# Routed expert FFN run two units behind: four hidden-piece buffers, extra PSUM banks, later output and send scheduling, and one reordered store in the attention tail

A Trainium2 kernel in raw Bass, reviewed for correctness before it was run.

## The reference

~~~python
import numpy as np
import jax
import jax.numpy as jnp
def _softmax(x, axis=-1):
    return jax.nn.softmax(x, axis=axis)
def _gelu(x):
    return jax.nn.gelu(x, approximate=True)
def _silu(x):
    return jax.nn.silu(x)
def _sigmoid(x):
    return jax.nn.sigmoid(x)
def _layernorm(x, axis=-1, eps=1e-05):
    m = jnp.mean(x, axis=axis, keepdims=True)
    v = jnp.var(x, axis=axis, keepdims=True)
    return (x - m) / jnp.sqrt(v + eps)
def _scatter_add(tgt, idx, src, axis=0):
    return tgt.at[idx].add(src)
def _segment_sum(src, seg, n):
    return jax.ops.segment_sum(src, seg, n)
kernel_name = 'mk_adj_ffn_d1_adj_r2_8495fe'
def setup_inputs(seed: int=0):
    np.random.seed(seed)
    _w = jnp.asarray
    def _rec_inputs():
        import jax
        import jax.numpy as jnp
        _gk = jax.random.key(seed)
        x = -0.000929 + 1 * jax.random.normal(jax.random.fold_in(_gk, 1), (128, 128, 128), jnp.float32)
        _w = (1.0 + jnp.arange(128, dtype=jnp.float32)) ** (-0.5)
        _w = _w / _w.mean()
        _pij = jnp.clip(0.0625 * _w[:, None] * _w[None, :], 0.0, 1.0)
        _a = jax.random.uniform(jax.random.fold_in(_gk, 2), (128, 128, 128)) < _pij
        _a = jnp.logical_or(_a, jnp.eye(128, dtype=bool))
        _af = _a.astype(jnp.float32)
        adj = _af
        return (x, adj)
    x, adj = _rec_inputs()
    def _L0_gnn_setup():
        import jax, jax.numpy as jnp
        import numpy as np
        B, N = (1, 2048)
        D_IN, D_OUT, H = (128, 128, 8)
        HD = D_OUT // H
        NEG = -9000000000000000.0
        def _xavier(key, shape):
            lim = np.sqrt(6.0 / (shape[0] + shape[1])).astype(np.float32)
            return jax.random.uniform(key, shape, jnp.float32, -lim, lim)
        key = jax.random.key(seed)
        ks = jax.random.split(key, 8)
        x = jax.random.normal(ks[0], (B, N, D_IN), jnp.float32)
        adj = (jax.random.uniform(ks[1], (B, N, N)) < 0.05).astype(jnp.float32)
        idx = jnp.arange(N)
        adj = adj.at[:, idx, idx].set(1.0)
        Wq = _xavier(ks[2], (D_IN, D_OUT))
        bq = jnp.zeros((D_OUT,), jnp.float32)
        Wk = _xavier(ks[3], (D_IN, D_OUT))
        bk = jnp.zeros((D_OUT,), jnp.float32)
        Wv = _xavier(ks[4], (D_IN, D_OUT))
        bv = jnp.zeros((D_OUT,), jnp.float32)
        Wo = _xavier(ks[5], (D_OUT, D_OUT))
        bo = jnp.zeros((D_OUT,), jnp.float32)
        return dict(x=x, adj=adj, Wq=Wq, bq=bq, Wk=Wk, bk=bk, Wv=Wv, bv=bv, Wo=Wo, bo=bo)
    _L0_gnn_all = _L0_gnn_setup()
    _L0_gnn_in = {k: v for k, v in _L0_gnn_all.items() if k in ('Wq', 'bq', 'Wk', 'bk', 'Wv', 'bv', 'Wo', 'bo')}
    del _L0_gnn_all
    def _L0_ffn_setup():
        import jax, jax.numpy as jnp
        import numpy as np
        B, S, D, F, E, K = (8, 1024, 128, 512, 8, 2)
        key = jax.random.key(seed)
        ks = jax.random.split(key, 10)
        s = 0.02
        return {'x': jax.random.normal(ks[0], (B, S, D), dtype=jnp.float32), 'Wr': jax.random.normal(ks[1], (D, E), dtype=jnp.float32) * s, 'W1s': jax.random.normal(ks[2], (D, F), dtype=jnp.float32) * s, 'b1s': jnp.zeros((F,), dtype=jnp.float32), 'W2s': jax.random.normal(ks[3], (F, D), dtype=jnp.float32) * s, 'b2s': jnp.zeros((D,), dtype=jnp.float32), 'W1p': jax.random.normal(ks[4], (E, D, F), dtype=jnp.float32) * s, 'b1p': jnp.zeros((E, F), dtype=jnp.float32), 'W2p': jax.random.normal(ks[5], (E, F, D), dtype=jnp.float32) * s, 'b2p': jnp.zeros((E, D), dtype=jnp.float32)}
    _L0_ffn_all = _L0_ffn_setup()
    _L0_ffn_in = {k: v for k, v in _L0_ffn_all.items() if k in ('Wr', 'W1s', 'b1s', 'W2s', 'b2s', 'W1p', 'b1p', 'W2p', 'b2p')}
    del _L0_ffn_all
    return {'x': x, 'adj': adj, 'L0_gnn_Wq': _L0_gnn_in['Wq'], 'L0_gnn_bq': _L0_gnn_in['bq'], 'L0_gnn_Wk': _L0_gnn_in['Wk'], 'L0_gnn_bk': _L0_gnn_in['bk'], 'L0_gnn_Wv': _L0_gnn_in['Wv'], 'L0_gnn_bv': _L0_gnn_in['bv'], 'L0_gnn_Wo': _L0_gnn_in['Wo'], 'L0_gnn_bo': _L0_gnn_in['bo'], 'L0_ffn_Wr': _L0_ffn_in['Wr'], 'L0_ffn_W1s': _L0_ffn_in['W1s'], 'L0_ffn_b1s': _L0_ffn_in['b1s'], 'L0_ffn_W2s': _L0_ffn_in['W2s'], 'L0_ffn_b2s': _L0_ffn_in['b2s'], 'L0_ffn_W1p': _L0_ffn_in['W1p'], 'L0_ffn_b1p': _L0_ffn_in['b1p'], 'L0_ffn_W2p': _L0_ffn_in['W2p'], 'L0_ffn_b2p': _L0_ffn_in['b2p']}
def reference(x, adj, L0_gnn_Wq, L0_gnn_bq, L0_gnn_Wk, L0_gnn_bk, L0_gnn_Wv, L0_gnn_bv, L0_gnn_Wo, L0_gnn_bo, L0_ffn_Wr, L0_ffn_W1s, L0_ffn_b1s, L0_ffn_W2s, L0_ffn_b2s, L0_ffn_W1p, L0_ffn_b1p, L0_ffn_W2p, L0_ffn_b2p):
    import jax
    import jax.numpy as jnp
    def _L0_gnn_ref(x, adj, Wq, bq, Wk, bk, Wv, bv, Wo, bo):
        import jax, jax.numpy as jnp
        import numpy as np
        B, N = (1, 2048)
        D_IN, D_OUT, H = (128, 128, 8)
        HD = D_OUT // H
        NEG = -9000000000000000.0
        def _xavier(key, shape):
            lim = np.sqrt(6.0 / (shape[0] + shape[1])).astype(np.float32)
            return jax.random.uniform(key, shape, jnp.float32, -lim, lim)
        b, n, _ = x.shape
        def split_heads(t):
            return t.reshape(b, n, H, HD).transpose(0, 2, 1, 3)
        q = split_heads(x @ Wq + bq)
        k = split_heads(x @ Wk + bk)
        v = split_heads(x @ Wv + bv)
        scores = jnp.einsum('bhqd,bhkd->bhqk', q, k) / np.float32(np.sqrt(HD))
        scores = jnp.where(adj[:, None, :, :] > 0, scores, jnp.float32(NEG))
        attn = jax.nn.softmax(scores, axis=-1)
        out = jnp.einsum('bhqk,bhkd->bhqd', attn, v)
        out = out.transpose(0, 2, 1, 3).reshape(b, n, D_OUT)
        return out @ Wo + bo
    def _L0_ffn_ref(x, Wr, W1s, b1s, W2s, b2s, W1p, b1p, W2p, b2p):
        import jax, jax.numpy as jnp
        import numpy as np
        B, S, D, F, E, K = (8, 1024, 128, 512, 8, 2)
        gelu = lambda t: jax.nn.gelu(t, approximate=False)
        shared = gelu(x @ W1s + b1s) @ W2s + b2s
        rw = jax.nn.softmax(x @ Wr, axis=-1)
        topw, topi = jax.lax.top_k(rw, K)
        topw = topw / jnp.sum(topw, axis=-1, keepdims=True)
        mask = jnp.sum(jax.nn.one_hot(topi, E, dtype=topw.dtype) * topw[..., None], axis=-2)
        h = gelu(jnp.einsum('bsd,edf->bsef', x, W1p) + b1p)
        priv = jnp.einsum('bsef,efd->bsed', h, W2p) + b2p
        routed = jnp.einsum('bsed,bse->bsd', priv, mask)
        return shared + routed
    x = x + _L0_gnn_ref(_layernorm(x, axis=-1), adj, L0_gnn_Wq, L0_gnn_bq, L0_gnn_Wk, L0_gnn_bk, L0_gnn_Wv, L0_gnn_bv, L0_gnn_Wo, L0_gnn_bo)
    x = x + _L0_ffn_ref(_layernorm(x, axis=-1), L0_ffn_Wr, L0_ffn_W1s, L0_ffn_b1s, L0_ffn_W2s, L0_ffn_b2s, L0_ffn_W1p, L0_ffn_b1p, L0_ffn_W2p, L0_ffn_b2p)
    return x
_drawn_inputs = setup_inputs
def setup_inputs(seed=0):
    import zlib
    import numpy as np
    out = dict(_drawn_inputs(seed))
    spreads = {'L0_gnn_bq': (0.0, 0.1),
     'L0_gnn_bk': (0.0, 0.8),
     'L0_gnn_bv': (0.0, 0.1),
     'L0_gnn_bo': (0.0, 0.1),
     'L0_ffn_b1s': (0.0, 0.386),
     'L0_ffn_b2s': (0.0, 0.1),
     'L0_ffn_b1p': (0.0, 0.521),
     'L0_ffn_b2p': (0.0, 0.1)}
    factors = {}
    for name, (base, spread) in spreads.items():
        noise = np.random.default_rng([zlib.crc32(name.encode()), seed]).standard_normal(out[name].shape)
        drawn = base * np.exp(spread * noise) if base else spread * noise
        out[name] = jnp.asarray(drawn.astype(out[name].dtype))
    for name, factor in factors.items():
        out[name] = (out[name] * factor).astype(out[name].dtype)
    return out
~~~

## The kernel before

This version passed the check below.

Parts that the change does not touch are left out, as marked.

~~~python
from contextlib import ExitStack
import concourse.bass as bass
from concourse import mybir
ALU = mybir.AluOpType
ACT = mybir.ActivationFunctionType
AX_X = mybir.AxisListType.X
F32 = mybir.dt.float32
U32 = mybir.dt.uint32
I32 = mybir.dt.int32
F16 = mybir.dt.float16
BF16 = mybir.dt.bfloat16
P = 128
NT = 128
GT = 4
NG = NT // GT
H = 8
HD = 16
VW = 2 * HD
HH = H // 2
NEG = -9000000000000000.0
EPS = 1e-5
E = 8
EA = E + 1
FC = 4
F = FC * P
TOP = 2
SHARED = E
UT = GT * P
WHOLE = TOP * NT * P // UT - E
HALF = UT // 2
NU = WHOLE + (TOP * NT * P - WHOLE * UT) // HALF + E
ROW = P + 2
REGION = NT * P + UT
assert REGION % P == 0 and (E - 1) * REGION // P + NT <= 2048
BLANK = E * REGION
SENT = NG - 3
KEPT = NG
SCALE_COLS = (NT + 1) * E
XS = 64.0
WS = 64.0
HS = 16.0
def attention_phase(nc, ctx, d, x_res, x_rows, row_words, logits, rt, row_sent, xT_dram, slots_dram):
    def sb(name, shape, dt=F32):
        return ctx.enter_context(nc.sbuf_tensor(name, shape, dt))
    def ps(name, shape, dt=F32):
        return ctx.enter_context(nc.psum_tensor(name, shape, dt))
    def sem(name):
        return ctx.enter_context(nc.semaphore(name))
    ident = sb("ident", [P, P])
    ident16 = sb("ident16", [P, P], F16)
    identb = sb("identb", [P, P], BF16)
    ones = sb("ones", [P, P])
    wq, wk, wv, wo = (sb(n, [P, P]) for n in ("wq", "wk", "wv", "wo"))
    wr = sb("wr", [P, E])
    wr64 = sb("wr64", [P, E])
    wr16 = sb("wr16", [P, 2, E], F16)
    cols = sb("cols", [P, 3])
    parity = sb("parity", [P, 2])
    eq = sb("eq", [P, GT, E])
    key = sb("key", [P, GT])
    pick = rt.pick
    count = pick[:, :, GT]
# ... lines 63 to 71 left out
    QT = sb("QT", [P, 2, GT * P])
    KT = sb("KT", [P, 2, 2, GT * P])
    V = sb("V", [P, 2, GT, H, VW])
# ... lines 75 to 80 left out
    x16 = sb("x16", [P, GT, 2, P], F16)
    xT = sb("xT", [P, 2, 2, GT * P], F16)
    bn1 = sb("bn1", [P, GT, 6])
    mv1 = sb("mv1", [P, 2, GT, 2])
# ... lines 85 to 94 left out
    S = ps("S", [P, 4, 512])
    PT = ps("PT", [P, HH, P])
    OD = ps("OD", [P, 512])
    ON = ps("ON", [P, 512])
    M0 = ps("M0", [P, 512])
    S_heads = S[:, :, 0:2 * P].rearrange("p r (e k) -> p r e k", e=2)
    RANK = ON[:, H * VW:H * VW + GT * E].rearrange("p (j e) -> p j e", e=E)
# ... lines 102 to 119 left out
    LAST_ROWS = {NG - 2: xnT, NG - 1: QT[:, 1]}
# ... lines 121 to 128 left out
    LAST = {(NG - 2, "aT"): S[:, 0], (NG - 2, "out"): S[:, 1], (NG - 1, "aT"): S[:, 2], (NG - 1, "out"): S[:, 3]}
# ... lines 130 to 152 left out
    NCONST = 13
# ... lines 154 to 157 left out
    def _(sp):
# ... lines 159 to 166 left out
        def load_x(g, q):
            if not isinstance(g, int) or g >= 2:
                sp.wait_ge(x_loaded[q], g // 2 * 16 if isinstance(g, int) else (g - q) * 8)
            sp.dma_start(x_res[:, bass.ds(g * GT, GT), :],
                         d["x"][bass.ds(g * GT, GT)].rearrange("b t c -> t b c")).then_inc(x_loaded[q], 16)
        def load_adj(g, q):
            wait(sp, "mask_ready", g - 1)
            sp.dma_start(adj[:, q], d["adj"][bass.ds(g * GT, GT)].rearrange("b t c -> t b c")).then_inc(adj_loaded[q], 16)
        def store_xT(g, q):
            rows_turned(sp, g)
            sp.dma_start(xT_dram[bass.ds(g, 1)].rearrange("o p a t -> p o a t"),
                         xT[:, q].unsqueeze(1)).then_inc(xT_stored[q], 16)
        def keep_rows(g):
            wait(sp, "split_done", g + 1)
            sp.dma_start(x_rows[:, bass.ds(g * GT, GT), 0:2 * P], rows16(g).rearrange("p j a c -> p j (a c)"))\
                .then_inc(s["rows_kept"], 16)
        def turn_rows(g, q):
            done = last_turned[g] if isinstance(g, int) and g in last_turned else s["x2T_in"]
            for j in range(GT):
                sp.dma_start_transpose(xT[:, q, :, j * P:(j + 1) * P], rows16(g)[:, j].rearrange("p a c -> p (a c)"))\
                    .then_inc(done, 16)
        load_x(0, 0)
# ... lines 189 to 196 left out
        keep_rows(0)
        turn_rows(0, 0)
        with sp.Fori(3, NG // 2 - 1) as r:
            load_adj(2 * r, 0)
            load_x(2 * r + 2, 0)
            store_xT(2 * r - 6, 0)
            keep_rows(2 * r - 5)
            turn_rows(2 * r - 5, 1)
            load_adj(2 * r + 1, 1)
            load_x(2 * r + 3, 1)
            store_xT(2 * r - 5, 1)
            keep_rows(2 * r - 4)
            turn_rows(2 * r - 4, 0)
        load_adj(NG - 2, 0)
        store_xT(NG - 8, 0)
        keep_rows(NG - 7)
        turn_rows(NG - 7, 1)
        load_adj(NG - 1, 1)
        store_xT(NG - 7, 1)
        keep_rows(NG - 6)
        turn_rows(NG - 6, 0)
        for g in range(NG - 6, NG - 2):
            if g + 1 == NG - 2:
                keep_rows(g + 1)
                turn_rows(g + 1, (g + 1) % 2)
                store_xT(g, g % 2)
            else:
                store_xT(g, g % 2)
                keep_rows(g + 1)
                turn_rows(g + 1, (g + 1) % 2)
        keep_rows(NG - 1)
        turn_rows(NG - 1, 1)
        store_xT(NG - 2, 0)
        store_xT(NG - 1, 1)
        sp.wait_ge(s["rows_kept"], 16 * NG)
        sp.wait_ge(xT_stored[0], 16 * NG // 2)
        sp.wait_ge(xT_stored[1], 16 * NG // 2)
    def pair_blocks(eng, step):
        step(-1, 1)
        step(0, 0)
        step(1, 1)
        step(2, 0)
        step(3, 1)
        with eng.Fori(2, NG // 2 - 1) as r:
            step(2 * r, 0)
            step(2 * r + 1, 1)
        step(NG - 2, 0)
        step(NG - 1, 1)
    @nc_block.gpsimd
    def _(pool):
# ... lines 247 to 253 left out
        def norm1(g, q):
# ... lines 255 to 261 left out
            pool.tensor_tensor(xn[:], xg, mv1[:, q, :, 0:1].to_broadcast([P, GT, P]),
                               ALU.subtract).then_inc(s["xc1_done"], 1)
            wait(pool, "rs1_done", g + 1)
            wait(pool, "xc1_done", g + 1)
# ... lines 266 to 268 left out
            wait(pool, "xn_ready", g + 1)
            if isinstance(g, int) and g == 0:
                pool.wait_ge(prep, 11)
            pool.tensor_tensor(xg, xg, out_bias[:].unsqueeze(1).to_broadcast([P, GT, P]),
                               ALU.add).then_inc(s["bias_added"], 1)
        def split(g):
# ... lines 275 to 279 left out
            pool.tensor_tensor(xc2[:], x_res[:, bass.ds(g * GT, GT), :], mv2[:, :, 0:1].to_broadcast([P, GT, P]),
                               ALU.subtract).then_inc(s["xc2_done"], 1)
            wait(pool, "rs2_done", g + 1)
            wait(pool, "xc2_done", g + 1)
# ... lines 284 to 296 left out
            wait(pool, "xs2_done", g + 1)
            pool.tensor_copy(rows[:, :, 0], xc2[:]).then_inc(s["hi_done"], 1)
            wait(pool, "hi_done", g + 1)
            pool.tensor_tensor(rows[:, :, 1], xc2[:], rows[:, :, 0], ALU.subtract).then_inc(s["split_done"], 1)
        def mask(g, q):
            pool.wait_ge(adj_loaded[q], (g // 2 + 1) * 16)
# ... lines 303 to 338 left out
    def _(dve):
# ... lines 340 to 347 left out
        dve.wait_ge(prep, 9)
        dve.tensor_tensor(wr16[:, 1], wr64[:], wr16[:, 0], ALU.subtract).then_inc(prep, 1)
        dve.wait_ge(ids_set, 1)
        dve.tensor_scalar(phase, distance, E - 1, None, ALU.bitwise_and).then_inc(scan_steps, 1)
# ... lines 352 to 363 left out
        def stats1(g, q):
            set_up(dve, g)
            dve.wait_ge(x_loaded[q], (g // 2 + 1) * 16 if isinstance(g, int) else (g - q) * 8 + 16)
            wait(dve, "xn_ready", g - 1)
            wait(dve, "aggr1", g)
# ... lines 369 to 378 left out
        def keep_K(g, q):
            wait(dve, "k_ps", g + 1)
            dve.tensor_scalar(KT[:, q, 0], M0[:, :], parity[:, 0:1], kb[:, 0:1], ALU.mult, ALU.add).then_inc(s["k_even"], 1)
        def residual(g, bank=M0):
            wait(dve, "out_ps", g + 1)
            wait(dve, "bias_added", g + 1)
            xg = x_res[:, bass.ds(g * GT, GT), :]
            dve.tensor_tensor(xg, bank[:, :].rearrange("p (j c) -> p j c", j=GT), xg, ALU.add).then_inc(s["x2_done"], 1)
        def stats2(g):
            set_up(dve, g)
# ... lines 389 to 409 left out
        def softmax_shift(t, b):
# ... lines 411 to 415 left out
            dve.tensor_tensor(probs[:, b].rearrange("p (r e) k -> p r e k", e=2), S_heads,
                              smax[:].rearrange("p (r e) -> p r e", e=2).unsqueeze(3).to_broadcast([P, 4, 2, P]),
                              ALU.subtract).then_inc(s["sub_done"], 1)
        def choose(g, q):
            set_up(dve, g)
# ... lines 421 to 496 left out
    def _(act):
        act.wait_ge(prep, 8)
        def evac(task, g, q):
            if task == "xT":
                wait(act, "xT_ps", g + 1)
                act.activation(xnT[:], M0[:, :], ACT.Copy).then_inc(s["xT_sb"], 1)
            elif task == "Q":
                wait(act, "q_ps", g + 1)
                act.activation(QT[:, q], M0[:, :], ACT.Identity, bias=qb[:], scale=0.25).then_inc(s["q_sb"], 1)
            elif task == "K":
                wait(act, "k_ps", g + 1)
                wait(act, "k_even", g + 1)
                act.activation(KT[:, q, 1], M0[:, :], ACT.Identity, bias=kb[:, 1:2],
                               scale=parity[:, 1:2]).then_inc(s["k_sb"], 1)
            elif task == "V":
                wait(act, "v_ps", g + 1)
                act.activation(V[:, q, :, :, 0:HD].rearrange("p j h c -> p (j h) c"),
                               M0[:, :].rearrange("p (j c) -> p j c", c=HD), ACT.Copy).then_inc(s["v_sb"], 1)
            elif task == "aT":
                wait(act, "aT_ps", g + 1)
                act.activation(attnT[:], last_bank(g, task)[:, :], ACT.Copy).then_inc(s["aT_sb"], 1)
            elif task == "lg":
                set_up(act, g)
                wait(act, "lg_ps", g + 1)
                act.activation(logits[:, bass.ds(g * GT, GT), :], M0[:, 0:GT * E].rearrange("p (j e) -> p j e", e=E),
                               ACT.Copy, scale=1.0 / (XS * WS)).then_inc(s["lg_sb"], 1)
        def keep_transposed(t, half):
            wait(act, "pt_ps", 2 * t + half + 1)
# ... lines 525 to 527 left out
        def step(g, q):
            for j in range(GT):
# ... lines 530 to 534 left out
                if has(t, 1, NT):
                    act.activation(pT[:, (j - 1) % 2, 0:HH], keep_transposed(t - 1, 0), ACT.Copy).then_inc(s["pt_sb"], 1)
                if a and has(a[1]):
                    evac(*a)
                if has(t, 1, NT):
                    act.activation(pT[:, (j - 1) % 2, HH:H], keep_transposed(t - 1, 1), ACT.Copy).then_inc(s["pt_sb"], 1)
                if has(t, 0, NT):
                    wait(act, "sub_done", t + 1)
                    pr = probs[:, j % 2]
                    act.activation(pr, pr, ACT.Exp).then_inc(s["exp_done"], 1)
                if has(t, 2, NT):
                    wait(act, "pv_ps", t - 1)
                    act.activation(oT[:], OD[:, 0:2 * P].rearrange("p (a t) -> p a t", a=2), ACT.Copy).then_inc(s["o_sb"], 1)
        def drain():
            evac("lg", NG - 4, 0)
            act.activation(pT[:, 1, 0:HH], keep_transposed(NT - 1, 0), ACT.Copy).then_inc(s["pt_sb"], 1)
            evac("aT", NG - 2, 0)
            act.activation(pT[:, 1, HH:H], keep_transposed(NT - 1, 1), ACT.Copy).then_inc(s["pt_sb"], 1)
            for t in (NT - 2, NT - 1):
                wait(act, "pv_ps", t + 1)
                act.activation(oT[:], OD[:, 0:2 * P].rearrange("p (a t) -> p a t", a=2), ACT.Copy).then_inc(s["o_sb"], 1)
            evac("aT", NG - 1, 1)
            for g in range(NG - 3, NG):
# ... lines 558 to 561 left out
    def _(pe):
# ... lines 563 to 565 left out
        def m0_task(task, g, q, step_g):
# ... lines 567 to 572 left out
            elif task in "QK":
                m0_free(pe, task, step_g)
                mm = pe.matmul(M0[:, :], (wq if task == "Q" else wk)[:], xnT[:], start=True, stop=True)
                mm.then_inc(s["q_ps" if task == "Q" else "k_ps"], 1)
            elif task == "V":
                m0_free(pe, task, step_g)
# ... lines 579 to 718 left out
def router_phase(nc, ctx, d, f, rt, logits, row_words, row_sent, xT_dram, slots_dram):
    def sb(name, shape, dt=F32):
        return ctx.enter_context(nc.sbuf_tensor(name, shape, dt))
    def sem(name):
        return ctx.enter_context(nc.semaphore(name))
    CH = 8
    CT = NT // CH
# ... lines 726 to 730 left out
    NB = EA * FC
    bias_rows = sb("bias_rows", [NB, P])
    R = f.Y[:, :].rearrange("p b j c -> p b (j c)")
# ... lines 734 to 747 left out
    def _(sp):
        sp.dma_start(f.hid[:, 0], d["W1s"]).then_inc(w_loaded[0], 16)
        sp.dma_start(f.hid[:, 1].rearrange("p (c d) -> p c d", c=FC),
                     d["W2s"].rearrange("(c p) d -> p c d", p=P)).then_inc(w_loaded[1], 16)
# ... lines 752 to 759 left out
    def _(act):
        for n, parts in enumerate(shared_parts):
            st = f.hid[:, n]
            act.wait_ge(w_loaded[n], 16)
            act.activation(st, st, ACT.Copy, scale=WS).then_inc(w_scaled, 1)
            act.wait_ge(w_scaled, n + 1)
            act.activation(parts[0], st, ACT.Copy).then_inc(w_hi, 1)
        act.wait_ge(biases_ps, 1)
        act.activation(f.biases[:, :, :], f.B6[:, 0:NB].rearrange("p (e c) -> p e c", c=FC), ACT.Copy).then_inc(biases_sb, 1)
        act.wait_ge(diff_ready, 1)
        act.activation(rt.e2[:], diff[:], ACT.Exp).then_inc(exp2_ready, 1)
        act.wait_ge(exp2_ready, 1)
    @block.gpsimd
    def _(pool):
        for g in range(SENT, KEPT):
            if g == KEPT - 1:
                for n, parts in enumerate(shared_parts):
                    pool.wait_ge(w_hi, n + 1)
                    pool.tensor_tensor(parts[1], f.hid[:, n], parts[0], ALU.subtract).then_inc(w_lo, 1)
            for j in range(GT):
                pool.wait_ge(row_sent[j], 16 * g)
# ... lines 781 to 788 left out
    def _(pe):
        pe.wait_ge(c_loaded, 16 * 3)
        pe.transpose(f.B6[:, 0:NB], bias_rows[:], f.ident[0:NB, 0:NB]).then_inc(biases_ps, 1)
        pe.wait_ge(biases_sb, 1)
        pe.wait_ge(pick2_ready, 1)
# ... lines 794 to 803 left out
        for c in range(CH):
            for b in range(2):
                first, end = max(c * CT, b * NT // 2), (b + 1) * NT // 2
                if first < end:
                    pe.matmul(R_tiles[:, first:end], counts[:, c], rt.later[:, (first - c * CT) * E:(end - c * CT) * E],
                              start=False, stop=c == (CH if b else CH // 2) - 1)
        pe.matmul(totals, rt.ones[:], counts1, start=True, stop=False)
        for c in range(CH):
# ... lines 812 to 814 left out
    def _(dve):
# ... lines 816 to 825 left out
        then(dve.tensor_reduce(m2[:], logits[:], AX_X, ALU.max))
        dve.tensor_tensor(diff[:], m2[:], rt.top1[:], ALU.subtract).then_inc(diff_ready, 1)
        then(dve.tensor_tensor(eq, logits[:], wide(m2[:]), ALU.is_equal))
        then(dve.tensor_tensor(eq, eq, keys, ALU.mult))
# ... lines 830 to 833 left out
        dve.wait_ge(ranks_ps, 1)
        then(dve.tensor_tensor(eq, R_tiles, pick2, ALU.mult))
        with nc.allow_low_precision(reason="whole numbers below 2 ** 24"):
            then(dve.tensor_reduce(rt.pair_slot[:, :, 1], eq, AX_X, ALU.add))
        then(dve.tensor_copy(rt.tot[:], totals))
        dve.wait_ge(b2_loaded, 16)
class Ffn:
    def __init__(self, nc, ctx, logits):
        def ps(name, shape, dt=F32):
            return ctx.enter_context(nc.psum_tensor(name, shape, dt))
        def sb(name, shape, dt=F32):
            return ctx.enter_context(nc.sbuf_tensor(name, shape, dt))
        self.w1 = sb("w1", [P, 2, EA, F], F16)
        self.w2 = sb("w2", [P, 2, EA, FC, P], F16)
        self.biases = sb("biases", [P, EA, FC])
        self.b2 = logits[:, :, :].rearrange("p t e -> p (t e)").rearrange("p (e c) -> p e c", c=P)
        self.b2s = sb("b2s_rows", [P, P])
        self.scaled_by_act = FC - 1
        self.hid = sb("hid", [P, FC, F])
        self.Z = ps("Z", [P, FC, UT])
        self.Y = ps("Y", [P, 2, GT, P])
        self.B6 = ps("B6", [P, 512])
        self.B7 = ps("B7", [P, 512])
        self.h16 = sb("h16", [P, 2, 2, FC, F], F16)
        self.xT = sb("xTu", [P, 2, 2, UT], F16)
        self.ident = sb("ident_f", [P, P])
    def semaphores(self, nc, ctx, kind):
        def sem(name):
            return ctx.enter_context(nc.semaphore(f"{name}_{kind}"))
        self.xT_ready = [sem("xT_ready0"), sem("xT_ready1")]
        self.z_ps, self.gelu_done, self.hi_done, self.lo_done = sem("z_ps"), sem("gelu"), sem("hhi"), sem("hlo")
        self.y_ps, self.y_read = sem("y_ps"), sem("y_read")
        self.scaled = sem("scaled")
    def hidden(self, pe, u, e, b, w=UT):
        for c in range(FC):
            if not (isinstance(u, int) and u == 0):
                pe.wait_ge(self.gelu_done, u * FC + (c + 1 - FC))
            for n, (k, m) in enumerate(((0, 0), (0, 1), (1, 0))):
                mm = pe.matmul(self.Z[:, c, 0:w], self.w1[:, k, :, c * P:(c + 1) * P][:, e, :], self.xT[:, b, m, 0:w],
                               start=n == 0, stop=n == 2)
            mm.then_inc(self.z_ps, 1)
    def output(self, pe, u, e, b, w=UT):
        pe.wait_ge(self.lo_done, u * FC + FC)
        if not (isinstance(u, int) and u < 2):
            pe.wait_ge(self.y_read, u - 1)
        for j in range(w // P):
            for c in range(FC):
                for n, (k, m) in enumerate(((0, 0), (0, 1), (1, 0))):
                    mm = pe.matmul(self.Y[:, b, j], self.h16[:, b, k, c, j * P:(j + 1) * P], self.w2[:, m, :, c][:, e, :],
                                   start=c == 0 and n == 0, stop=c == FC - 1 and n == 2)
        mm.then_inc(self.y_ps, 1)
    def activate(self, act, u, bias, b, w=UT):
        def hi(c):
            act.wait_ge(self.gelu_done, u * FC + c + 1)
            if c == 0 and not (isinstance(u, int) and u < 2):
                act.wait_ge(self.y_ps, u - 1)
            act.activation(self.h16[:, b, 0, c, 0:w], self.hid[:, c, 0:w], ACT.Copy, scale=HS).then_inc(self.hi_done, 1)
        for c in range(FC):
            act.wait_ge(self.z_ps, u * FC + c + 1)
            if not (isinstance(u, int) and u == 0):
                act.wait_ge(self.lo_done, u * FC + (c + 1 - FC))
            if 0 < c <= self.scaled_by_act:
                hi(c - 1)
            act.activation(self.hid[:, c, 0:w], self.Z[:, c, 0:w], ACT.Gelu, bias=bias[:, c:c + 1],
                           scale=1.0 / (XS * WS)).then_inc(self.gelu_done, 1)
        if self.scaled_by_act == FC:
            hi(FC - 1)
    def lows(self, dve, u, b, w=UT):
        for c in range(FC):
            if c < self.scaled_by_act:
                dve.wait_ge(self.hi_done, u * self.scaled_by_act + c + 1)
            else:
                dve.wait_ge(self.gelu_done, u * FC + c + 1)
                dve.tensor_scalar(self.h16[:, b, 0, c, 0:w], self.hid[:, c, 0:w], HS, None, ALU.mult).then_inc(self.scaled, 1)
                dve.wait_ge(self.scaled, u * (FC - self.scaled_by_act) + c - self.scaled_by_act + 1)
            dve.scalar_tensor_tensor(out=self.h16[:, b, 1, c, 0:w], in0=self.hid[:, c, 0:w], scalar=HS,
                                     in1=self.h16[:, b, 0, c, 0:w], op0=ALU.mult, op1=ALU.subtract).then_inc(self.lo_done, 1)
def shared_phase(nc, ctx, d, f, rt, x_res, pair_weight, x_rows, row_words, row_sent, xT_dram, slots_dram):
    def sb(name, shape, dt=F32):
        return ctx.enter_context(nc.sbuf_tensor(name, shape, dt))
    def sem(name):
        return ctx.enter_context(nc.semaphore(name))
    NW = TOP * E
    NS = 4
    spare = x_rows[:, :, :].rearrange("p t c -> p (t c)")
    stage = spare[:, 0:2 * NS * F].bitcast(F32).rearrange("p (n f) -> p n f", n=NS)
    passed, terms = (spare[0:1, 2 * NS * F + 2 * n * NU * E:2 * NS * F + 2 * (n + 1) * NU * E].bitcast(F32)
                     .rearrange("p (u e) -> p u e", e=E) for n in range(2))
    FREED = 7
    STAGE = 12
    blank = sb("blank", [P, ROW], U32)
    unit_ids = sb("unit_ids", [1, NU])
    den = sb("den", [P, NT])
    count = sb("count", [P, E])
    need = sb("need", [P, E])
    need_i = sb("need_i", [P, E], I32)
    first = sb("first", [P, E])
    last = sb("last", [P, E])
    stride = sb("stride", [P, E])
    whole = sb("whole", [P, E + 1])
    upto = sb("upto", [P, E])
# ... lines 935 to 945 left out
    U = NG
    w_src = [d["W1p"][e] for e in range(E)] + [d["W2p"][e].rearrange("(c p) d -> p c d", p=P) for e in range(E)]
    def w_parts(n):
        return [f.w1[:, k, n] if n < E else f.w2[:, k, n - E].rearrange("p c d -> p (c d)") for k in range(2)]
    def rows_gone(eng):
        for j in range(GT):
            eng.wait_ge(row_sent[j], 16 * (NG + FREED))
    @block.sync
    def _(sp):
        sp.dma_start(f.b2, d["b2p"].unsqueeze(0).to_broadcast([P, E, P])).then_inc(b2_in, 16)
        sp.dma_start(unit_ids[:], d["unit-ids"].unsqueeze(0)).then_inc(c_loaded, 16)
        sp.dma_start(blank[:, P:P + 1], d["no_pair"]).then_inc(c_loaded, 16)
        def stage_weight(n):
            if n >= NS:
                sp.wait_ge(w_split, n - NS + 1)
            st = stage[:, n % NS]
            sp.dma_start(st if n < E else st.rearrange("p (c d) -> p c d", c=FC), w_src[n]).then_inc(w_staged[n % NS], 16)
        def blank_rows(at):
            sp.dma_start(slots_dram[bass.ds(at, UT), :].rearrange("(p j) c -> p j c", p=P),
                         blank[:].unsqueeze(1).to_broadcast([P, GT, ROW])).then_inc(blanked, 16)
        staged = 0
        for u in range(2, U):
            sp.wait_ge(f.z_ps, u * FC - FC)
            sp.dma_start(f.xT[:, u % 2].unsqueeze(1), xT_dram[u:u + 1].rearrange("o p a t -> p o a t"))\
                .then_inc(f.xT_ready[u % 2], 16)
            if u == STAGE:
# ... lines 972 to 985 left out
    def _(pool):
# ... lines 987 to 993 left out
        for u in range(NG):
            pool.wait_ge(f.z_ps, u * FC + 1)
            for t in range(u * GT, (u + 1) * GT):
                scatter(t, 1)
# ... lines 998 to 1000 left out
    def _(pe):
        def unit(u, b):
            pe.wait_ge(f.xT_ready[b], u * 8 + 16 if b == 0 else u * 8 + 8)
            f.hidden(pe, u, SHARED, b)
            if not (isinstance(u, int) and u < 1):
# ... lines 1006 to 1015 left out
    def _(act):
        def unit(u, b):
            f.activate(act, u, f.biases[:, SHARED], b)
        unit(0, 0)
# ... lines 1020 to 1024 left out
    def _(dve):
# ... lines 1026 to 1030 left out
        def add(u, b):
            dve.wait_ge(f.y_ps, u + 1)
            xg = x_res[:, u * GT:(u + 1) * GT, :]
            dve.scalar_tensor_tensor(out=xg, in0=f.Y[:, b], scalar=1.0 / (HS * WS), in1=xg,
# ... lines 1035 to 1039 left out
        def units_of_experts():
# ... lines 1041 to 1062 left out
            then(dve.tensor_scalar(half_stride[:], half_stride[:], float(UT), float(REGION), ALU.mult, ALU.add))
            then(dve.scalar_tensor_tensor(out=half_stride[:], in0=need[:], scalar=-float(HALF), in1=half_stride[:],
                                          op0=ALU.mult, op1=ALU.add))
            then(dve.tensor_scalar(first[:, 0:1], whole[:, 0:1], float(UT), -float(WHOLE * HALF), ALU.mult, ALU.add))
            dve.tensor_copy(tail_at[:], rt.tot[0:1]).then_inc(tails_known, 1)
        def table_of_units():
            dve.wait_ge(c_loaded, 32)
            for units, ends, strides in ((slice(0, WHOLE), upto, stride), (slice(WHOLE, NU), last, half_stride)):
                n = units.stop - units.start
                then(dve.tensor_tensor(passed[:, units], ends[0:1].unsqueeze(1).to_broadcast([1, n, E]),
# ... lines 1073 to 1078 left out
            then(dve.tensor_copy(rt.unit_expert[:], expert_f[:]))
            then(dve.tensor_scalar(start_f[:, WHOLE:NU], start_f[:, WHOLE:NU], first[0:1, 0:1], None, ALU.add))
            for units, rows in ((slice(0, WHOLE), UT), (slice(WHOLE, NU), HALF)):
                then(dve.scalar_tensor_tensor(out=start_f[:, units], in0=unit_ids[:, units], scalar=float(rows),
                                              in1=start_f[:, units], op0=ALU.mult, op1=ALU.add))
            then(dve.tensor_scalar(start_f[:], start_f[:], float(BLANK), None, ALU.min))
            then(dve.tensor_copy(rt.unit_start[:], start_f[:]))
        def split_weight(n):
# ... lines 1087 to 1090 left out
            dve.scalar_tensor_tensor(out=lo, in0=stage[:, n % NS], scalar=WS, in1=hi,
                                     op0=ALU.mult, op1=ALU.subtract).then_inc(w_split, 1)
        dve.wait_ge(b2_in, 16)
        dve.tensor_tensor(f.b2, f.b2, f.b2s[:].unsqueeze(1).to_broadcast([P, E, P]), ALU.add).then_inc(b2_added, 1)
        split = 0
        for u in range(U):
            f.lows(dve, u, u % 2)
            if u >= 1:
                add(u - 1, 1 - u % 2)
            if u == 3:
                weights_of_pairs()
            if u == 4:
                units_of_experts()
            if u == STAGE:
                rows_gone(dve)
                table_of_units()
            if u > STAGE and split < NW:
                split_weight(split)
                split += 1
        add(U - 1, 1)
def routed_phase(nc, ctx, d, f, x_rows, unit_expert, unit_start, slots_dram, pairs_dram):
    def sem(name):
        return ctx.enter_context(nc.semaphore(name))
    f.semaphores(nc, ctx, "r")
    spare = x_rows[:, :, :].rearrange("p t c -> p (t c)")
    NY = 2
    NIN = 8
    LEAD = 6
    f.xT = spare[:, 0:NIN * 2 * UT].rearrange("p (n a t) -> p n a t", n=NIN, a=2)
    at = NIN * 2 * UT
    y_sb = [spare[:, at + n * 2 * UT:at + (n + 1) * 2 * UT].bitcast(F32).rearrange("p (j c) -> p j c", c=P)
            for n in range(NY)]
    at += NY * 2 * UT
    pair_of = [spare[:, at + n * 2 * GT:at + (n + 1) * 2 * GT].bitcast(U32) for n in range(NIN)]
    f.scaled_by_act = FC - 2
    slot_halves = slots_dram.bitcast(F16)
    turned = [sem(f"rows_turned{n}") for n in range(NIN)]
    numbers_in = [sem(f"numbers_in{n}") for n in range(NIN)]
    sent = [sem(f"y_sent{n}") for n in range(NY)]
    block = ctx.enter_context(nc.Block())
    U = NU
    def octets(eng, unit):
        for u in range(NIN):
            unit(u, u, UT, UT)
        with eng.Fori(1, WHOLE // NIN) as r:
            for n in range(NIN):
                unit(NIN * r + n, n, UT, UT)
        for n in range(NIN):
            unit(WHOLE + n, n, HALF, HALF if n >= 1 else UT)
        with eng.Fori(WHOLE // NIN + 1, NU // NIN) as r:
            for n in range(NIN):
                unit(NIN * r + n, n, HALF, HALF)
    def turns(u, n, buffers):
        return (u - n) * (16 // buffers)
    def early(u, n=0):
        return isinstance(u, int) and u < n
    @block.sync
    def _(sp):
        def load(u, n, w, w1):
            if not early(u, LEAD):
                sp.wait_ge(f.y_read, u + 1 - LEAD)
            row = sp.value_load(unit_start[0:1, bass.ds(u, 1)], min_val=0, max_val=BLANK)
            sp.dma_start_transpose(f.xT[:, n, :, 0:w], slot_halves[bass.ds(row, w), 0:2 * P]).then_inc(turned[n], 16)
            sp.dma_start(pair_of[n][:, 0:w // P].unsqueeze(2), slots_dram[bass.ds(row, w), P:P + 1].rearrange("(j p) o -> p j o", p=P),
                         allow_slow_non_contiguous=True)\
                .then_inc(numbers_in[n], 16)
        octets(sp, load)
    @block.gpsimd
    def _(pool):
        def send(u, n, w):
            pool.wait_ge(f.y_read, u + 1)
            pool.wait_ge(numbers_in[n], turns(u, n, NIN) + 16)
            for j in range(w // P):
                pool.indirect_dma_start(
                    pairs_dram,
                    bass.IndirectOffsetOnAxis(ap=pair_of[n][:, j:j + 1], axis=0),
                    y_sb[n % NY][:, j], None,
                    bounds_check=TOP * NT * P - 1, oob_is_err=False).then_inc(sent[n % NY], 16)
        for u in range(NU):
            send(u, u % NIN, UT if u < WHOLE else HALF)
        for n in range(NY):
            pool.wait_ge(sent[n], 16 * (WHOLE * GT + (NU - WHOLE) * HALF // P) // NY)
    @block.tensor
    def _(pe):
        def expert(u):
            return pe.value_load(unit_expert[0:1, bass.ds(u, 1)], min_val=0, max_val=E - 1)
        def unit(u, n, w, w1):
            pe.wait_ge(turned[n], turns(u, n, NIN) + 16)
            f.hidden(pe, u, expert(u), n, w)
            if not early(u, 1):
                f.output(pe, u - 1, expert(u - 1), 1 - n % 2, w1)
        octets(pe, unit)
        f.output(pe, U - 1, expert(U - 1), 1, HALF)
    @block.scalar
    def _(act):
        def unit(u, n, w, w1):
            e = act.value_load(unit_expert[0:1, bass.ds(u, 1)], min_val=0, max_val=E - 1)
            f.activate(act, u, f.biases[:, e], n % 2, w)
        octets(act, unit)
    @block.vector
    def _(dve):
        def sends_before(u, n, w):
            if w == UT:
                return turns(u, n, NY) * GT
            return turns(WHOLE, 0, NY) * GT + (turns(u, n, NY) - turns(WHOLE, 0, NY)) * (HALF // P)
        def keep_y(u, n, w):
            e = dve.value_load(unit_expert[0:1, bass.ds(u, 1)], min_val=0, max_val=E - 1)
            dve.wait_ge(f.y_ps, u + 1)
            if not early(u, NY):
                dve.wait_ge(sent[n % NY], sends_before(u, n % NY, w))
            dve.scalar_tensor_tensor(out=y_sb[n % NY][:, 0:w // P], in0=f.Y[:, n % 2, 0:w // P], scalar=1.0 / (HS * WS),
                                     in1=f.b2[:, bass.ds(e, 1)].to_broadcast([P, w // P, P]),
                                     op0=ALU.mult, op1=ALU.add).then_inc(f.y_read, 1)
        def unit(u, n, w, w1):
            f.lows(dve, u, n % 2, w)
            if not early(u, 1):
                keep_y(u - 1, (n - 1) % NIN, w1)
        octets(dve, unit)
        keep_y(U - 1, NIN - 1, HALF)
def combine_phase(nc, ctx, x_res, pair_weight, pairs_dram, out):
    def sem(name):
        return ctx.enter_context(nc.semaphore(name))
    CT = 8
    NB = 3
    y = ctx.enter_context(nc.sbuf_tensor("y_pairs", [P, NB, TOP, CT, P], F32))
    loaded = [sem(f"pairs_in{n}") for n in range(NB)]
    first_added, both_added, stored = sem("first_added"), sem("both_added"), sem("stored")
    block = ctx.enter_context(nc.Block())
    steps = NT // CT
    pairs = pairs_dram[0:TOP * NT * P, :].rearrange("(k p t) c -> p k t c", k=TOP, p=P)
    @block.sync
    def _(sp):
        for i in range(steps):
            if i >= NB:
                sp.wait_ge(both_added, i - NB + 1)
            for k in range(TOP):
                sp.dma_start(y[:, i % NB, k], pairs[:, k, i * CT:(i + 1) * CT, :]).then_inc(loaded[i % NB], 16)
    @block.scalar
    def _(act):
        for i in range(steps):
            act.wait_ge(both_added, i + 1)
            act.dma_start(out[i * CT:(i + 1) * CT].rearrange("b t c -> t b c"),
                          x_res[:, i * CT:(i + 1) * CT, :]).then_inc(stored, 16)
        act.wait_ge(stored, 16 * steps)
    @block.vector
    def _(dve):
        for i in range(steps):
            dve.wait_ge(loaded[i % NB], 16 * TOP * (i // NB + 1))
            for k in range(TOP):
                if k:
                    dve.wait_ge(first_added, i + 1)
                for t in range(CT):
                    xt = x_res[:, i * CT + t, :]
                    ins = dve.scalar_tensor_tensor(out=xt, in0=y[:, i % NB, k, t],
                                                   scalar=pair_weight[:, i * CT + t, k:k + 1], in1=xt,
                                                   op0=ALU.mult, op1=ALU.add)
                ins.then_inc(both_added if k else first_added, 1)
class Routing:
    def __init__(self, nc, ctx):
        def sb(name, shape, dt=F32):
            return ctx.enter_context(nc.sbuf_tensor(name, shape, dt))
# ... lines 1252 to 1263 left out
def build(nc, d, out):
    xT_dram = nc.dram_tensor("xT_dram", (NG, P, 2, UT), F16).ap()
    slots_dram = nc.dram_tensor("slots_dram", (BLANK + UT, ROW), U32).ap()
    pairs_dram = nc.dram_tensor("pairs_dram", (TOP * NT * P, P), F32).ap()
    with ExitStack() as whole:
        def sb(name, shape, dt=F32, ctx=whole):
            return ctx.enter_context(nc.sbuf_tensor(name, shape, dt))
        x_res = sb("x_res", [P, NT, P])
        pair_weight = sb("pair_weight", [P, NT, TOP])
        with ExitStack() as mid:
# ... lines 1274 to 1277 left out
            row_sent = [mid.enter_context(nc.semaphore(f"row_sent{i}")) for i in range(GT)]
# ... lines 1279 to 1290 left out
_INS = ["x", "adj"] + ["L0_gnn_" + n for n in ("Wq", "bq", "Wk", "bk", "Wv", "bv", "Wo", "bo")] + \
       ["L0_ffn_" + n for n in ("Wr", "W1s", "b1s", "W2s", "b2s", "W1p", "b1p", "W2p", "b2p")]
def kernel(**inputs):
# ... lines 1294 to 1310 left out
    for name, a in arrays.items():
        fed[f"in_{name}_dram"] = a
        d[name.split("_")[-1] if name in _INS else name] = nc.dram_tensor(
            f"in_{name}_dram", a.shape, _mybir.dt.from_np(a.dtype), kind="ExternalInput").ap()
    out = nc.dram_tensor("out_0_dram", (NT, P, P), _mybir.dt.float32, kind="ExternalOutput").ap()
# ... lines 1316 to 1319 left out
~~~

## The change

The change lets the second matmul of a routed unit trail the first by two units (`LATE = 2`), so TensorE need not wait for the gelu and split chain of the unit just before. To allow this, `f.pieces` grows from two `h16` buffers to four, with the two new ones placed in the spare part of `x_rows`. Odd units put hidden chunks 2 and 3 in `B6` and `B7`, which gives those chunks two units of slack. The sends of whole units are paced against `z_ps`, and one xT store is issued before a group of transposes.

~~~diff
--- before.py
+++ after.py
@@ -34,8 +34,9 @@
 assert REGION % P == 0 and (E - 1) * REGION // P + NT <= 2048
 BLANK = E * REGION
 SENT = NG - 3
 KEPT = NG
+LATE = 2
 SCALE_COLS = (NT + 1) * E
 XS = 64.0
 WS = 64.0
 HS = 16.0
@@ -217,10 +218,10 @@
         turn_rows(NG - 6, 0)
         for g in range(NG - 6, NG - 2):
             if g + 1 == NG - 2:
                 keep_rows(g + 1)
+                store_xT(g, g % 2)
                 turn_rows(g + 1, (g + 1) % 2)
-                store_xT(g, g % 2)
             else:
                 store_xT(g, g % 2)
                 keep_rows(g + 1)
                 turn_rows(g + 1, (g + 1) % 2)
@@ -854,8 +855,9 @@
         self.Y = ps("Y", [P, 2, GT, P])
         self.B6 = ps("B6", [P, 512])
         self.B7 = ps("B7", [P, 512])
         self.h16 = sb("h16", [P, 2, 2, FC, F], F16)
+        self.pieces = [self.h16[:, b] for b in range(2)]
         self.xT = sb("xTu", [P, 2, 2, UT], F16)
         self.ident = sb("ident_f", [P, P])
     def semaphores(self, nc, ctx, kind):
         def sem(name):
@@ -863,14 +865,21 @@
         self.xT_ready = [sem("xT_ready0"), sem("xT_ready1")]
         self.z_ps, self.gelu_done, self.hi_done, self.lo_done = sem("z_ps"), sem("gelu"), sem("hhi"), sem("hlo")
         self.y_ps, self.y_read = sem("y_ps"), sem("y_read")
         self.scaled = sem("scaled")
+    def piece(self, b):
+        return self.pieces[b % len(self.pieces)]
+    def bank(self, b, c):
+        if b % 2 and c >= FC - 2:
+            return (self.B6, self.B7)[c - (FC - 2)]
+        return self.Z[:, c]
     def hidden(self, pe, u, e, b, w=UT):
         for c in range(FC):
-            if not (isinstance(u, int) and u == 0):
-                pe.wait_ge(self.gelu_done, u * FC + (c + 1 - FC))
+            back = 2 if c >= FC - 2 else 1
+            if not (isinstance(u, int) and u < back):
+                pe.wait_ge(self.gelu_done, u * FC + (c + 1 - back * FC))
             for n, (k, m) in enumerate(((0, 0), (0, 1), (1, 0))):
-                mm = pe.matmul(self.Z[:, c, 0:w], self.w1[:, k, :, c * P:(c + 1) * P][:, e, :], self.xT[:, b, m, 0:w],
+                mm = pe.matmul(self.bank(b, c)[:, 0:w], self.w1[:, k, :, c * P:(c + 1) * P][:, e, :], self.xT[:, b, m, 0:w],
                                start=n == 0, stop=n == 2)
             mm.then_inc(self.z_ps, 1)
     def output(self, pe, u, e, b, w=UT):
         pe.wait_ge(self.lo_done, u * FC + FC)
@@ -878,24 +887,24 @@
             pe.wait_ge(self.y_read, u - 1)
         for j in range(w // P):
             for c in range(FC):
                 for n, (k, m) in enumerate(((0, 0), (0, 1), (1, 0))):
-                    mm = pe.matmul(self.Y[:, b, j], self.h16[:, b, k, c, j * P:(j + 1) * P], self.w2[:, m, :, c][:, e, :],
+                    mm = pe.matmul(self.Y[:, b % 2, j], self.piece(b)[:, k, c, j * P:(j + 1) * P], self.w2[:, m, :, c][:, e, :],
                                    start=c == 0 and n == 0, stop=c == FC - 1 and n == 2)
         mm.then_inc(self.y_ps, 1)
     def activate(self, act, u, bias, b, w=UT):
         def hi(c):
             act.wait_ge(self.gelu_done, u * FC + c + 1)
-            if c == 0 and not (isinstance(u, int) and u < 2):
-                act.wait_ge(self.y_ps, u - 1)
-            act.activation(self.h16[:, b, 0, c, 0:w], self.hid[:, c, 0:w], ACT.Copy, scale=HS).then_inc(self.hi_done, 1)
+            if c == 0 and not (isinstance(u, int) and u < len(self.pieces)):
+                act.wait_ge(self.y_ps, u + 1 - len(self.pieces))
+            act.activation(self.piece(b)[:, 0, c, 0:w], self.hid[:, c, 0:w], ACT.Copy, scale=HS).then_inc(self.hi_done, 1)
         for c in range(FC):
             act.wait_ge(self.z_ps, u * FC + c + 1)
             if not (isinstance(u, int) and u == 0):
                 act.wait_ge(self.lo_done, u * FC + (c + 1 - FC))
             if 0 < c <= self.scaled_by_act:
                 hi(c - 1)
-            act.activation(self.hid[:, c, 0:w], self.Z[:, c, 0:w], ACT.Gelu, bias=bias[:, c:c + 1],
+            act.activation(self.hid[:, c, 0:w], self.bank(b, c)[:, 0:w], ACT.Gelu, bias=bias[:, c:c + 1],
                            scale=1.0 / (XS * WS)).then_inc(self.gelu_done, 1)
         if self.scaled_by_act == FC:
             hi(FC - 1)
     def lows(self, dve, u, b, w=UT):
@@ -903,12 +912,12 @@
             if c < self.scaled_by_act:
                 dve.wait_ge(self.hi_done, u * self.scaled_by_act + c + 1)
             else:
                 dve.wait_ge(self.gelu_done, u * FC + c + 1)
-                dve.tensor_scalar(self.h16[:, b, 0, c, 0:w], self.hid[:, c, 0:w], HS, None, ALU.mult).then_inc(self.scaled, 1)
+                dve.tensor_scalar(self.piece(b)[:, 0, c, 0:w], self.hid[:, c, 0:w], HS, None, ALU.mult).then_inc(self.scaled, 1)
                 dve.wait_ge(self.scaled, u * (FC - self.scaled_by_act) + c - self.scaled_by_act + 1)
-            dve.scalar_tensor_tensor(out=self.h16[:, b, 1, c, 0:w], in0=self.hid[:, c, 0:w], scalar=HS,
-                                     in1=self.h16[:, b, 0, c, 0:w], op0=ALU.mult, op1=ALU.subtract).then_inc(self.lo_done, 1)
+            dve.scalar_tensor_tensor(out=self.piece(b)[:, 1, c, 0:w], in0=self.hid[:, c, 0:w], scalar=HS,
+                                     in1=self.piece(b)[:, 0, c, 0:w], op0=ALU.mult, op1=ALU.subtract).then_inc(self.lo_done, 1)
 def shared_phase(nc, ctx, d, f, rt, x_res, pair_weight, x_rows, row_words, row_sent, xT_dram, slots_dram):
     def sb(name, shape, dt=F32):
         return ctx.enter_context(nc.sbuf_tensor(name, shape, dt))
     def sem(name):
@@ -1121,8 +1130,10 @@
     y_sb = [spare[:, at + n * 2 * UT:at + (n + 1) * 2 * UT].bitcast(F32).rearrange("p (j c) -> p j c", c=P)
             for n in range(NY)]
     at += NY * 2 * UT
     pair_of = [spare[:, at + n * 2 * GT:at + (n + 1) * 2 * GT].bitcast(U32) for n in range(NIN)]
+    f.pieces = f.pieces + [spare[:, at + n * 2 * FC * UT:at + (n + 1) * 2 * FC * UT].rearrange("p (k c t) -> p k c t", k=2, c=FC)
+                           for n in range(2)]
     f.scaled_by_act = FC - 2
     slot_halves = slots_dram.bitcast(F16)
     turned = [sem(f"rows_turned{n}") for n in range(NIN)]
     numbers_in = [sem(f"numbers_in{n}") for n in range(NIN)]
@@ -1135,9 +1146,9 @@
         with eng.Fori(1, WHOLE // NIN) as r:
             for n in range(NIN):
                 unit(NIN * r + n, n, UT, UT)
         for n in range(NIN):
-            unit(WHOLE + n, n, HALF, HALF if n >= 1 else UT)
+            unit(WHOLE + n, n, HALF, HALF if n >= LATE else UT)
         with eng.Fori(WHOLE // NIN + 1, NU // NIN) as r:
             for n in range(NIN):
                 unit(NIN * r + n, n, HALF, HALF)
     def turns(u, n, buffers):
@@ -1160,8 +1171,10 @@
         def send(u, n, w):
             pool.wait_ge(f.y_read, u + 1)
             pool.wait_ge(numbers_in[n], turns(u, n, NIN) + 16)
             for j in range(w // P):
+                if j == 2 and u + LATE + 1 < U:
+                    pool.wait_ge(f.z_ps, (u + LATE + 1) * FC + 3)
                 pool.indirect_dma_start(
                     pairs_dram,
                     bass.IndirectOffsetOnAxis(ap=pair_of[n][:, j:j + 1], axis=0),
                     y_sb[n % NY][:, j], None,
@@ -1176,17 +1189,18 @@
             return pe.value_load(unit_expert[0:1, bass.ds(u, 1)], min_val=0, max_val=E - 1)
         def unit(u, n, w, w1):
             pe.wait_ge(turned[n], turns(u, n, NIN) + 16)
             f.hidden(pe, u, expert(u), n, w)
-            if not early(u, 1):
-                f.output(pe, u - 1, expert(u - 1), 1 - n % 2, w1)
+            if not early(u, LATE):
+                f.output(pe, u - LATE, expert(u - LATE), (n - LATE) % NIN, w1)
         octets(pe, unit)
-        f.output(pe, U - 1, expert(U - 1), 1, HALF)
+        for u in range(U - LATE, U):
+            f.output(pe, u, expert(u), u % NIN, HALF)
     @block.scalar
     def _(act):
         def unit(u, n, w, w1):
             e = act.value_load(unit_expert[0:1, bass.ds(u, 1)], min_val=0, max_val=E - 1)
-            f.activate(act, u, f.biases[:, e], n % 2, w)
+            f.activate(act, u, f.biases[:, e], n, w)
         octets(act, unit)
     @block.vector
     def _(dve):
         def sends_before(u, n, w):
@@ -1201,13 +1215,14 @@
             dve.scalar_tensor_tensor(out=y_sb[n % NY][:, 0:w // P], in0=f.Y[:, n % 2, 0:w // P], scalar=1.0 / (HS * WS),
                                      in1=f.b2[:, bass.ds(e, 1)].to_broadcast([P, w // P, P]),
                                      op0=ALU.mult, op1=ALU.add).then_inc(f.y_read, 1)
         def unit(u, n, w, w1):
-            f.lows(dve, u, n % 2, w)
-            if not early(u, 1):
-                keep_y(u - 1, (n - 1) % NIN, w1)
+            f.lows(dve, u, n, w)
+            if not early(u, LATE):
+                keep_y(u - LATE, (n - LATE) % NIN, w1)
         octets(dve, unit)
-        keep_y(U - 1, NIN - 1, HALF)
+        for u in range(U - LATE, U):
+            keep_y(u, u % NIN, HALF)
 def combine_phase(nc, ctx, x_res, pair_weight, pairs_dram, out):
     def sem(name):
         return ctx.enter_context(nc.semaphore(name))
     CT = 8
~~~

## The check

The check is the build for the chip, then a run in the instruction-level simulator with its race detector on. The run must end, and the outputs must be finite and agree with the reference within bounds. The ways it can end:

A. it passes
B. a data race: two accesses to the same memory (SBUF, PSUM or DRAM) that nothing orders, a PSUM bank conflict among them
C. a semaphore race: a wait that different increments can meet, or an increment or clear that is not ordered with a wait and can change what the wait sees
D. deadlock or hang: instructions wait on each other for ever, whether the build finds the cycle, the simulator stops, or the run times out
E. NaN or inf turns up in an output or on the way
F. wrong values: finite, but they differ from the reference by more than the check allows
G. a read of memory that was never written or still holds another tile's data, or an access out of bounds
H. the build refuses the kernel: no space, an operand or instruction that the hardware rules do not allow, or a check of the builder such as low-precision accumulation
I. the chip stops the program with an error

## The review, before the run

**New pieces in `spare` (least trusted).** Offsets are in fp16 elements per partition.
- `f.xT` takes `[0, 8192)`, since 8·2·512 = 8192.
- `y_sb` takes `[8192, 10240)`, and `at += NY * 2 * UT` leaves `at = 10240`.
- `pair_of` takes `at + n * 2 * GT` for n = 0..7, which is `[10240, 10304)`. `at` is not advanced after it.
- The added line starts at `at + n * 2 * FC * UT` with the same `at`, so `pieces[2]` is `[10240, 14336)` and `pieces[3]` is `[14336, 18432)`.

All eight `pair_of` buffers therefore lie inside `pieces[2]`, at k=0, c=0, columns 0..63.

**Who touches those bytes.**
- SP loads `pair_of[n]` by DMA, counted only on `numbers_in[n]`. Units 0..5 load with no wait, because `early(u, LEAD)` holds.
- ACT writes `self.piece(b)[:, 0, c, 0:w]` for every u with u % 4 == 2, first at unit 2, c = 0.
- Before that write ACT has waited on `gelu_done` and `z_ps`. PE behind it waited on `turned[n]`. Nothing on that path waits on `numbers_in`.
- Only Pool waits on `numbers_in`, and only after `y_read`. Issuing both DMAs from SP does not order their completion; the Trainium skill's "DMA: Bandwidth & Descriptors" page says only the completion semaphore does.

So the number DMAs for units 0..5 and ACT's write at unit 2 are unordered writes to the same bytes.

A second conflict follows. The load for unit 6 waits `y_read >= 1`, while PE reads `pieces[2]` for `output(2)` in its unit 4. Nothing orders that read with the DMA into `pair_of[6]`.

**Values, if no race were reported.** DVE runs `lows(2)` before `keep_y(0)`, so ACT has overwritten `pair_of[0]` before Pool can pass `y_read >= 1`. The indices become pairs of fp16 gelu values. Most are out of range and dropped by `oob_is_err=False`, so rows of `pairs_dram` stay unwritten for the combine phase.

**Piece reuse.** ACT waits `y_ps >= u + 1 - 4`, so output u-4 has finished reading. In the shared phase the length is 2 and the wait is u-1, as before. Safe apart from the overlap.

**PSUM banks.** Chunks 0 and 1 reuse `Z` after one unit, with `back = 1`. Chunks 2 and 3 alternate between `Z` and `B6`/`B7`, and the wait of `(u-2)*FC + c + 1` covers the last reader. In the visible code `B6` is otherwise used only in the router's block. Safe.

**Y.** `b % 2` keeps parity, since (n-2) % 8 has the parity of n. `output` waits `y_read >= u - 1`. Safe.

**Tail counts.** WHOLE = 56 and NU = 80. `HALF if n >= LATE else UT` gives units 54 and 55 width 512. The last two units are handled after `octets` on both PE and DVE. `sends_before` still counts four sends per whole unit and two per half. Safe.

**Pool pacing.** `j == 2` occurs only for whole units, u ≤ 55. The wait is for hidden chunk 2 of unit u+3. That needs `output(u)` and gelu through part of unit u+2. `keep_y(u)` waits only on the sends of u-2, so no cycle arises.

**Ring reuse.** `load(u)` waits `y_read >= u - 5`. `keep_y(u-6)` waited for the sends of u-8, so slot u % 8 is free of its own previous user.

**Attention tail.** `store_xT(NG-3)` waits on the transposes of group NG-3, already issued. Moving it before `turn_rows(NG-2)` makes those transposes wait for them too, but adds no visible cycle.

**Space, dtype.** 18432 elements fit: 128 rows hold at least 2·128 each, so at least 32768. The fp16 view matches `h16`.

Chances: A 4%, B 83%, C 2%, D 2%, E 2%, F 4%, G 2%, H 1%, I 0%.

Forecast: B

## The result

The version failed with a data race.

~~~text
RaceCondition: Single-core race (core 0)
WRITE(x_rows) without proper synchronization with prior op WRITE(x_rows) that updates numbers_in2 to 16, but this WRITE only waited on numbers_in2 >= 0. The prior op is SDMA packets on HWDGE queue of SP (qSPDynamicHW) engines 0,1,2,3,4,5,6,7,8,9,10,11,12,13,14,15 (#340 on engine 0).
Prior Instruction I-7321 :  SP DMACopy out=[dt.uint32@x_rows_set+5128:[[16640, 128], [1, 4], [1, 1]], R64[SP_bcreg0_lo:SP_bcreg0_hi]] in=[dt.uint32@slots_dram_set:R[SP_tmp_7319][[130, 128], [16640, 4], [1, 1]], R64[SP_bcreg0_lo:SP_bcreg0_hi]] queue=qSPDynamicHW mode=Copy oob_is_err=True cce_op=AluOpType.bypass single_packet=False ant_dge_precooked=True  update:S[numbers_in2]+=16
Current Instruction I-14948 : ACT Activation wait:S[gelu_r]>=9 out=[dt.float16@x_rows_set+10240:[[33280, 128], [1, 512]]] in=[dt.float32@hid_set:[[2048, 128], [1, 512]], 0, 16, 0] func=ActivationFunctionType.Copy  update:S[hhi_r]++1
~~~

## The repair

A later version passed the same check. Against the failing version:

~~~diff
--- before.py
+++ after.py
@@ -1125,18 +1125,19 @@
     NY = 2
     NIN = 8
     LEAD = 6
     f.xT = spare[:, 0:NIN * 2 * UT].rearrange("p (n a t) -> p n a t", n=NIN, a=2)
     at = NIN * 2 * UT
     y_sb = [spare[:, at + n * 2 * UT:at + (n + 1) * 2 * UT].bitcast(F32).rearrange("p (j c) -> p j c", c=P)
             for n in range(NY)]
     at += NY * 2 * UT
     pair_of = [spare[:, at + n * 2 * GT:at + (n + 1) * 2 * GT].bitcast(U32) for n in range(NIN)]
+    at += NIN * 2 * GT
     f.pieces = f.pieces + [spare[:, at + n * 2 * FC * UT:at + (n + 1) * 2 * FC * UT].rearrange("p (k c t) -> p k c t", k=2, c=FC)
                            for n in range(2)]
     f.scaled_by_act = FC - 2
     slot_halves = slots_dram.bitcast(F16)
     turned = [sem(f"rows_turned{n}") for n in range(NIN)]
     numbers_in = [sem(f"numbers_in{n}") for n in range(NIN)]
     sent = [sem(f"y_sent{n}") for n in range(NY)]
     block = ctx.enter_context(nc.Block())
     U = NU
~~~

## Why

**The fault.** The routed phase carves `x_rows` by hand with a running offset `at`. Two lines start from the same value of it:

- `pair_of = [spare[:, at + n * 2 * GT:at + (n + 1) * 2 * GT].bitcast(U32) for n in range(NIN)]`
- `f.pieces = f.pieces + [spare[:, at + n * 2 * FC * UT:at + (n + 1) * 2 * FC * UT]...`

In fp16 elements per partition, `f.xT` ends at 8192 and `y_sb` at 10240, so `at` is 10240. `pair_of` takes 8·8 = 64 elements, `[10240, 10304)`. In the version before, it was the last item, so leaving `at` unadvanced did no harm. The change adds a further item after it, and `pieces[2]` becomes `[10240, 14336)`. All eight `pair_of` buffers lie in its first 64 columns (k = 0, c = 0).

**The message.** The prior write is at uint32 offset 5128, which is fp16 offset 10256 = 10240 + 2·8. That is `pair_of[2]`, four words, elements 10256 to 10263, and its semaphore is `numbers_in2`. The current write is 512 fp16 elements from 10240, with `func=ActivationFunctionType.Copy` and an update of `hhi_r`. It is the copy in `hi(c)`. Its wait `gelu_r >= 9` equals `u * FC + c + 1` with u = 2 and c = 0, so it is the first hi copy of unit 2 into `piece(2)`.

**Why nothing orders them.** ACT's copy follows `gelu_done`, then `z_ps`, then PE's wait on `turned[2]`. SP issues the number DMA of unit 2 after that unit's transpose, under its own semaphore, so `turned[2]` says nothing about it. Only Pool waits on `numbers_in`, in `send`, after `y_read`. DVE raises `y_read` to 1 in `keep_y(0)`, which it runs after `lows(2)`, and `lows(2)` waits for this very hi copy. So the only wait on a `numbers_in` semaphore comes too late. The tool says the same: the write "only waited on numbers_in2 >= 0".

**Why number 2 is named.** This is not settled. The skill's DMA page says a completion increment lands only after every earlier write of its SDMA engine. Under that rule `turned[2]` could cover the number DMAs of units 0 and 1, and `numbers_in2` would be the first left open. Whether the tool credits this, and how many engines the transpose used, is not shown.

**The repair.** The single added line `at += NIN * 2 * GT` moves `at` to 10304. `pieces[2]` becomes `[10304, 14400)` and `pieces[3]` `[14400, 18496)`. The tool's access pattern gives `x_rows` 33280 fp16 elements per partition, so both fit. The two items no longer share a byte, so no ordering between them is needed. This cures the fault and does not merely silence the check.

The diff contains nothing else. The new PSUM banks, `LATE`, Pool's wait on `z_ps` and the reordered `store_xT` all stay as they were, and that version passed, so none of them is the cause of this failure. The output of the failing version is not shown.

## On a chip

Yes, by the code. If the number DMA lands first, ACT overwrites the row numbers before Pool's sends use them as scatter indices; if it lands after that copy but before the second matmul has read `pieces[2]`, it replaces hidden values there, so either of these orders corrupts data. No chip run is shown, so the size of the error is not known.

## The review in hindsight

The forecast was right, and the deciding step was carrying `at` through every slice: "`at` is not advanced after it", then `pair_of` in `[10240, 10304)` against `pieces[2]` in `[10240, 14336)`. The review also named the pair of accesses in the message, the number DMA on `numbers_in[n]` and ACT's write at unit 2, c = 0.

One step was broader than its support. The review called the number DMAs of units 0 to 5 all unordered with that write, on the ground that only a completion semaphore orders DMAs. It did not ask whether the completion of `turned[2]`, issued after the number DMAs of units 0 and 1, already covers those two. For units 2 to 5 the claim needs no such care, since their number DMAs are issued after the transpose of unit 2. The overlap and the letter do not depend on it.

## What to carry to other kernels

When buffers are cut from one tensor by a running offset, write out start and end of each with numbers, and check that the offset moves past every item. The item that used to be last is the one to look at when a change appends another after it. When two buffers do overlap, follow the actual semaphore chain: a wait on one DMA's semaphore proves nothing about a DMA issued later under another semaphore, even from the same engine.
